# A change to a kernel

A Trainium2 kernel in raw Bass. Each change is traced through the code before it is run; then its result is given, and at the end why.

## The inputs

From the reference program:

~~~python
kernel_name = 'mk_gnn_preln_d2_gnn_r8_570a43'
~~~

The reference program's inputs, by name, type and shape:

~~~text
x: float32 [6250, 160]
src: int32 [100000]
dst: int32 [100000]
edge_attr_16: float32 [100000, 16]
edge_attr_4: float32 [100000, 4]
node_vec1: float32 [6250, 1]
L0_gnn_wm000: float32 [64, 1, 64]
L0_gnn_wm011: float32 [64, 1, 32]
L0_gnn_wm101: float32 [32, 1, 32]
L0_gnn_wm110: float32 [32, 1, 64]
L0_gnn_lm0: float32 [64, 64]
L0_gnn_lm1: float32 [32, 32]
L0_gnn_wu000: float32 [64, 64, 64]
L0_gnn_wu011: float32 [64, 32, 32]
L0_gnn_wu101: float32 [32, 64, 32]
L0_gnn_wu110: float32 [32, 32, 64]
L0_gnn_lu0: float32 [64, 64]
L0_gnn_lu1: float32 [32, 32]
L1_gnn_W_ss: float32 [64, 64]
L1_gnn_W_sv: float32 [64, 32]
L1_gnn_W_vs: float32 [32, 32]
L1_gnn_W_vv: float32 [32, 64]
L1_gnn_W_rad: float32 [160, 16]
L1_gnn_b_rad: float32 [160]
L1_gnn_L_s: float32 [64, 64]
L1_gnn_L_v: float32 [32, 32]
~~~

## The kernel

This version passes the check below. Parts that the changes do not touch are left out, as marked.

~~~python
from contextlib import ExitStack
import concourse.bass as bass
from concourse import mybir
import numpy as np
P = 128
N, E = 6250, 100000
F, S, V = 160, 64, 32
NB = -(-N // P)
NBE = NB + NB % 2
NN = NB * P
EC = -(-E // P)
EN = EC * P
SW = 2 * P
W = (EN + NB * (SW - 1)) // SW
W = -(-W // 20) * 20
Q = -(-W // P)
R0, R1 = 8, 32
RZ = R1 + V
CH = 17
PIECES = EC // CH
assert PIECES * CH == EC and PIECES % 2 == 0
EARLY = 10
A0 = F + 6 * V + F
RH = 3 * V + F
XU = 3 * V + A0
TM = S + 3 * V + 3 * V
TW = TM + 3 * V
PSLOTS, TSLOTS = 10, 5
PAIRS = W // 2
PTURNS = PAIRS // PSLOTS
# ... lines 31 to 35 left out
assert PTURNS * PSLOTS == PAIRS and PSLOTS % TSLOTS == 0 and PSLOTS % 2 == 0
GZ = 2 * F + 2 * S
KC = A0 // P
HG = -(-NB // 4)
assert KC * P == A0
WB = 0
WT = KC * F
WU = WT + TM + 3 * V
WF = WU + F
WG = WF + 2 * F
W110 = WG + GZ
WC = W110 + 8 * S
WS = WC + V
C_ID, C_TRI, C_ONE, C_IOTA, C_WIN = 0, P, 2 * P, 3 * P, 4 * P
# ... lines 50 to 52 left out
def program(nc, xin, rec0, rec1, key0, key1, wsmall, wscale, wbig, const, out):
    f32, i32 = mybir.dt.float32, mybir.dt.int32
    ALU, ACT, AX = mybir.AluOpType, mybir.ActivationFunctionType, mybir.AxisListType
    ds = bass.ds
    ctx = ExitStack()
    with ctx:
        ctx.enter_context(nc.allow_non_contiguous_dma(reason="short tables"))
        def sb(name, shape, dt=f32):
            return ctx.enter_context(nc.sbuf_tensor(name, shape, dt))
        def sem(name):
# ... lines 63 to 69 stand in the diff
        baseD = [nc.dram_tensor(f"bases{l}", [1, Q * P], f32).ap() for l in range(2)]
        acc = sb("acc", [P, NB * A0])
        acc1 = acc[:, 0:NB * F]
        hS = sb("hS", [P, NB, F])
        RW = (TSLOTS * XU + 2 * P) * 4
        room = sb("room", [P, RW])
        ws = sb("ws", [P, WS])
# ... lines 77 to 80 left out
        srec = sb("srec", [P, 2, CH * R1], i32)
        spos = sb("spos", [P, 2, CH], i32)
        keyp = sb("keyp", [P, TSLOTS, 4])
        tab = sb("tab", [P, LEAD + W], i32)
        ps = ctx.enter_context(nc.psum_tensor("ps", [P, 8, 512], f32))
        ident, tri, ones, iota = (cst[:, c:c + P] for c in (C_ID, C_TRI, C_ONE, C_IOTA))
        at = [0]
# ... lines 88 to 95 left out
        dummy = [early(DUM * r).bitcast(i32) for r in (R0, R1)]
# ... lines 97 to 107 left out
        pos_ready, pos_stored = sem("pos_ready"), sem("pos_stored")
# ... lines 109 to 118 left out
        piece = [[sem(f"piece{l}{h}") for h in range(2)] for l in range(2)]
        sent = [[sem(f"sent{l}{h}") for h in range(2)] for l in range(2)]
# ... lines 121 to 128 left out
        added = [sem(f"added{l}") for l in range(2)]
        added_first = [sem(f"added_first{l}") for l in range(2)]
        attr_in, attr_t, attr_c, gate_mm, gate_done = sem("attr_in"), sem("attr_t"), sem("attr_c"), sem("gate_mm"), sem("gate_done")
        rwz_clear = sem("rwz_clear")
        e_mul, z_sum, v_add, s_add, msg = sem("e_mul"), sem("z_sum"), sem("v_add"), sem("s_add"), sem("msg")
        wbig_in, u_x_in = sem("wbig_in"), sem("u_x_in")
        agg_c, agg_t, agg_t_sb, agg_mm, agg_sb = sem("agg_c"), sem("agg_t"), sem("agg_t_sb"), sem("agg_mm"), sem("agg_sb")
        h_t, h_t_sb, z1_mm, z1_used = sem("h_t"), sem("h_t_sb"), sem("z1_mm"), sem("z1_used")
        u_norm, u_fin, g_made = sem("u_norm"), sem("u_fin"), sem("g_made")
        w000_scaled = sem("w000_scaled")
        z0_prod, z0_t, z0_t_sb, z0_mm = sem("z0_prod"), sem("z0_t"), sem("z0_t_sb"), sem("z0_mm")
# ... lines 140 to 150 stand in the diff
        at[0] = 0
        def part(words):
            at[0] += words
            assert at[0] <= RW
            return room[:, at[0] - words:at[0]]
        at[0] = 0
# ... lines 157 to 168 left out
        u0s = part(P)
        x1b = [part(3 * V) for _ in range(2)]
        cT = [acc[:, A0:A0 + 512], part(512)]
        o1, o1s = acc[:, 0:12 * V], acc[:, 12 * V:15 * V]
        st6, mv, jk = (acc[:, 15 * V + o:15 * V + o + k] for o, k in ((0, 6), (8, 4), (12, 1)))
        rwf = rwz.rearrange("p s c r -> p (s c r)")
# ... lines 175 to 182 stand in the diff
            assert at[0] <= NB * A0
            return acc[:, at[0] - words:at[0]]
        tb = late(TSLOTS * 4 * TW).rearrange("p (s c f) -> p s c f", s=TSLOTS, c=4)
        oh1 = late(TSLOTS * 4 * P).rearrange("p (s c f) -> p s c f", s=TSLOTS, c=4)
        sc = late(2 * 4 * F).rearrange("p (s c f) -> p s c f", s=2, c=4)
        mg = late(2 * 4 * F).rearrange("p (s c f) -> p s c f", s=2, c=4)
        gt = late(2 * 4 * F).rearrange("p (s c f) -> p s c f", s=2, c=4)
        mq = late(2 * 4 * 6 * V).rearrange("p (s c f) -> p s c f", s=2, c=4)
        azt = late(2 * 2 * P).rearrange("p (s f) -> p s f", s=2)
# ... lines 192 to 209 stand in the diff
            with loop(eng, 1, PTURNS - 1) as it:
                for s in range(PSLOTS):
                    one(it, s)
            for s in range(PSLOTS):
                one(PTURNS - 1, s)
        def at_least(eng, sem, value):
            if not isinstance(value, int) or value > 0:
                eng.wait_ge(sem, value)
        def pairs(eng, node):
            node(0, 0, first=True)
            node(1, 1)
            with loop(eng, 1, (NB - 1) // 2) as i:
# ... lines 222 to 226 left out
        def store_positions(sp, l, part):
            lo, hi = ((0, EARLY * CH), (EARLY * CH, EC))[part]
            sp.wait_ge(pos_ready, 2 * l + part + 1)
            sp.dma_start(posD[l][:, lo:hi], posi[:, lo:hi].bitcast(i32)).then_inc(pos_stored, 16)
        def fill(eng, l):
            eng.wait_ge(dummy_ready, l + 1)
            r = (R0, R1)[l]
            eng.dma_start(eD[l].rearrange("(p n m) r -> p n (m r)", p=P, m=DUM),
                          dummy[l].rearrange("p (o f) -> p o f", o=1).to_broadcast((P, FILLS, DUM * r))).then_inc(filled[l], 16)
        def send(sp, part):
            def one(j, h, first):
                k = j * 2 + h
                if not first:
                    sp.wait_ge(sent[0][h], j * (16 * CH))
                sp.dma_start(spos[:, h, :], posD[0][:, ds(k * CH, CH)]).then_inc(piece[0][h], 16)
                sp.dma_start(srec[:, h, 0:CH * R0], rec0[:, ds(k * (CH * R0), CH * R0)]).then_inc(piece[0][h], 16)
            sp.wait_ge(pos_stored, 16 * (part + 1))
# ... lines 244 to 246 left out
            with loop(sp, *((1, EARLY // 2), (EARLY // 2, PIECES // 2))[part]) as j:
                for h in range(2):
                    one(j, h, False)
        def load_tables(sp, l):
            sp.wait_ge(tabs_stored, 32 * (l + 1))
            if l == 1:
                sp.wait_ge(added[0], PAIRS)
# ... lines 254 to 256 left out
            for h in range(2):
                sp.wait_ge(sent[l][h], 16 * CH * (PIECES // 2))
        def records(sp, l, rw, used):
            def one(it, h):
                at_least(sp, used, it * PSLOTS + (h - 1) * HALF)
                sp.dma_start(rw[:, h * HALF:(h + 1) * HALF, :, :].rearrange("p s (w c) r -> p (s w) (c r)", w=2),
                             eD[l][ds((it * 2 + h) * (HALF * 2 * SW), HALF * 2 * SW), :].rearrange("(q p c) r -> p q (c r)", p=P, c=2)
# ... lines 264 to 266 left out
            with loop(sp, 1, PTURNS) as it:
                for h in range(2):
                    one(it, h)
        def nodes_io(sp):
            def rows(b):
                sp.wait_ge(t_sb, b + 1)
                sp.dma_start(tD[ds(b * P, P), :], tS).then_inc(u_t_out, 16)
            def one(b, first):
                if not first:
                    sp.wait_ge(y_done, b)
# ... lines 277 to 284 stand in the diff
            rows(NB - 1)
        @block.sync
        def _(sp):
            sp.dma_start(keys.bitcast(i32), key0).then_inc(in_key[0], 16)
            sp.dma_start(cst[:, :], const).then_inc(in_c, 16)
            fill(sp, 0)
            sp.dma_start(xs, xin.rearrange("(b p) f -> p b f", p=P)).then_inc(in_x, 16)
            sp.dma_start(ws[:, :], wsmall).then_inc(in_ws, 16)
# ... lines 293 to 304 left out
            store_tables(1)
            load_tables(sp, 0)
            records(sp, 0, rw0, summed[0])
            sp.wait_ge(summed[0], PAIRS)
            sp.dma_start(room[:, 0:S * S // 2 + V * V], wbig).then_inc(wbig_in, 16)
            nodes_io(sp)
# ... lines 311 to 329 stand in the diff
                    pool.wait_ge(piece[l][h], (j + 1) * 32)
                    pool.sem_inc(pool_go, 1)
                    for k in range(CH):
                        nc.gpsimd.indirect_dma_start(
# ... lines 334 to 350 stand in the diff
                        one(j - 1, 1)
                        fetch(j, 1, False)
                        one(j, 0)
                    one(PIECES // 2 - 1, 1)
                    for h in range(2):
                        pool.wait_ge(sent[l][h], 16 * CH * (PIECES // 2))
                else:
                    with loop(pool, 0, PIECES // 2) as j:
                        for h in range(2):
                            one(j, h)
            def rows_of(table, dst, idx, done):
                nc.gpsimd.indirect_dma_start(out=dst, out_offset=None, in_=table,
                                             in_offset=bass.IndirectOffsetOnAxis(ap=idx, axis=0)).then_inc(done, 16)
            def gather0(it, s):
# ... lines 365 to 367 left out
                at_least(pool, summed[0], q - TSLOTS + 1)
# ... lines 369 to 371 left out
            def gather1(it, s):
                q = it * PSLOTS + s
                if s % HALF == 0:
                    pool.wait_ge(rec_in[1][s // HALF], (it + 1) * 16)
                at_least(pool, v_add, q - TSLOTS + 1)
                pool.sem_inc(pool_go, 1)
                for c in range(4):
# ... lines 379 to 390 stand in the diff
            v = nc.vector
            class Steps:
                def __init__(self, s, start=0):
                    self.s, self.n, self.start = s, 0, start
                def inc(self, ins):
                    self.n += 1
# ... lines 397 to 401 left out
            for l, r in ((0, R0), (1, R1)):
                c.link(v.memset(dummy[l], 0))
                v.memset(dummy[l].rearrange("p (m r) -> p m r", r=r)[:, :, 1:2], 2 * NN).then_inc(dummy_ready, 1)
            def ranks(l):
                dve.wait_ge(in_key[l], 16)
                if l:
                    dve.wait_ge(pos_stored, 32)
# ... lines 409 to 412 left out
                for b in range(NBE):
                    dve.wait_ge(dv_cnt[l], b + 1)
                    v.tensor_scalar(eq[0], blkf, iota[:, ds(b, 1)], 0.0, ALU.is_equal, ALU.add,
                                    accum_out=cnt[:, ds(b, 1)]).then_inc(dv_cnt[l], 1)
# ... lines 417 to 422 left out
                c.link(v.tensor_scalar(nwin, tot, float(SW - 1), None, ALU.add))
# ... lines 424 to 426 left out
                c.link(v.tensor_tensor_scan(wend, ones[:, 0:NBE], nwin, 0.0, ALU.mult, ALU.add))
                c.link(v.tensor_tensor(exc, wend, nwin, ALU.subtract))
                c.link(v.tensor_scalar(exc, exc, float(SW), -1.0, ALU.mult, ALU.add))
                c.link(v.tensor_tensor(off, exc, ps[:, 0, 0:NBE], ALU.add))
                steps = 1
                for part, (lo, hi) in enumerate(((0, EARLY * CH), (EARLY * CH, EC))):
# ... lines 433 to 435 left out
                    for j in range(NBE // 2):
                        for h in range(2):
# ... lines 438 to 440 left out
                            v.tensor_tensor_scan(run[h][:, 0:m], ones[:, 0:1].to_broadcast((P, m)), eq[h][:, 0:m],
                                                 off[:, ds(b, 1)], ALU.mult, ALU.add).then_inc(dv_rank[l], 1)
                            dve.wait_ge(dv_rank[l], k + 1)
                            v.tensor_scalar(eq[1 - h][:, 0:m], blkf[:, lo:hi], iota[:, ds(b + 1, 1)], None,
                                            ALU.is_equal).then_inc(dv_rank[l], 1)
                            v.copy_predicated(rank[:, lo:hi], eq[h][:, 0:m].bitcast(i32), run[h][:, 0:m]).then_inc(dv_rank[l], 1)
                            if part == 0:
                                v.tensor_copy(off[:, ds(b, 1)], run[h][:, m - 1:m]).then_inc(dv_rank[l], 1)
# ... lines 449 to 452 left out
                for q in range(Q):
                    i = cst[:, C_WIN + q:C_WIN + q + 1]
                    c.link(v.tensor_scalar(mask[:, 0:NB], wend[:, 0:NB], i, None, ALU.is_le))
                    c.link(v.tensor_reduce(wb_[:, q:q + 1], mask[:, 0:NB], AX.X, ALU.add))
# ... lines 457 to 463 left out
            c.link(v.tensor_tensor(ws[:, :], ws[:, :], scl, ALU.mult))
            dve.wait_ge(in_x, 16)
            for b in range(NB):
                v.bn_stats(stats[:, ds(b, 1), :].rearrange("p b s -> p (b s)"),
                           xs[:, ds(b, 1), :].rearrange("p b s -> p (b s)")).then_inc(dv_bn, 1)
            dve.wait_ge(dv_bn, NB)
            me, mo, ve, vo = (stats[:, :, k:k + 1].rearrange("p b s -> p (b s)") for k in (1, 4, 2, 5))
            c.link(v.tensor_tensor(mean, me, mo, ALU.add))
# ... lines 472 to 474 left out
            c.link(v.tensor_tensor(var, ve, vo, ALU.add))
            c.link(v.tensor_scalar(var, var, 1.0 / F, EPS, ALU.mult, ALU.add))
            v.tensor_tensor(var, var, tmpn, ALU.add).then_inc(var_ready, 1)
# ... lines 478 to 481 left out
            c.link(v.tensor_tensor(hS[:, :, :], xs, over(mean), ALU.subtract))
            c.link(v.tensor_tensor(hS[:, :, :], hS[:, :, :], over(rstd), ALU.mult))
            v.tensor_scalar(hS[:, :, :], hS[:, :, :], 0.0, None, ALU.max).then_inc(h_ready, 1)
            ranks(1)
            dve.wait_ge(pos_stored, 64)
# ... lines 487 to 494 left out
            def one_hot(dst, key, n):
                return v.tensor_tensor(dst, iota.rearrange("p (o f) -> p o f", o=1).to_broadcast((P, n, P)),
                                       key.rearrange("p (c o) -> p c o", o=1).to_broadcast((P, n, P)), ALU.is_equal)
            def blocks_of(pair, n):
                _, numbers = nc.values_load_multi_w_load_instructions(
                    tab[0:1, ds(pair * 2 + LEAD, 2 * n)], engines=(mybir.EngineType.DVE,), min_val=0, max_val=NB - 1,
                    skip_runtime_bounds_check_because="the table's numbers are clamped to NB - 1 where they are made")
                return numbers
            def add0(q, s, w, block):
                if w == 0:
                    dve.wait_ge(summed[0], q + 1)
                    at_least(dve, added[0], q)
                else:
                    dve.wait_ge(added_first[0], q + 1)
                a = acc[:, ds(block * A0, A0)]
                v.tensor_tensor(a, a, ps[:, 2 * (s % 2) + w, :], ALU.add).then_inc((added_first, added)[w][0], 1)
            numbers0 = [None] * HALF
            def edges0(it, s):
                q, t5 = it * PSLOTS + s, s % TSLOTS
                behind = not (isinstance(it, int) and it == 0 and s == 0)
# ... lines 515 to 521 left out
                if behind:
# ... lines 523 to 525 left out
                if behind:
                    add0(q - 1, s - 1, 1, numbers0[t5][1])
            pair_turns(dve, edges0)
            last_two = blocks_of(PAIRS - 1, 1)
            for w in range(2):
                add0(PAIRS - 1, PSLOTS - 1, w, last_two[w])
            dve.wait_ge(added[0], PAIRS)
            dve.wait_ge(wbig_in, 16)
            v.tensor_scalar(w000, w000, 5120.0 ** -0.5, None, ALU.mult).then_inc(w000_scaled, 1)
            U_DVE, U_FIN = 5, 7
            def finish(b, k, first=False):
                po = ps[:, 7, 0:F]
                if k == 0:
                    dve.wait_ge(u_x_in, (b + 1) * 16)
                    v.tensor_tensor(xb, xb, hS[:, ds(b, 1), :].rearrange("p b f -> p (b f)"), ALU.add).then_inc(u_fin, 1)
# ... lines 541 to 547 stand in the diff
                                           o1s.rearrange("p (k w) -> p k w", k=3), 1.0 / 64,
                                           po[:, S:F].rearrange("p (k w) -> p k w", k=3), ALU.mult, ALU.add).then_inc(u_fin, 1)
                    dve.wait_ge(u_fin, b * U_FIN + 1)
                    v.tensor_tensor(y[:, 0:S], po[:, 0:S], xb[:, 0:S], ALU.add).then_inc(u_fin, 1)
                elif k == 2:
                    dve.wait_ge(u_fin, b * U_FIN + 3)
                    v.tensor_tensor(y[:, S:F], y[:, S:F], xb[:, S:F], ALU.add).then_inc(y_done, 1)
                elif k == 3:
                    dve.wait_ge(y_done, b + 1)
# ... lines 557 to 562 left out
                elif k == 5:
                    dve.wait_ge(u_fin, b * U_FIN + 7)
                    v.tensor_scalar(mv[:, 2:3], mv[:, 1:2], EPS, None, ALU.add).then_inc(u_var, 1)
            def normalised(b, k):
# ... lines 567 to 569 left out
                elif k == 1:
                    dve.wait_ge(u_norm, b * 2 + 1)
                    v.tensor_scalar(hb, y, mv[:, 0:1], mv[:, 3:4], ALU.subtract, ALU.mult).then_inc(u_norm, 1)
                else:
                    dve.wait_ge(u_norm, b * 2 + 2)
                    v.tensor_scalar(hb, hb, 0.0, None, ALU.max).then_inc(h2_done, 1)
            def node(b, p, first=False):
# ... lines 577 to 581 left out
                def z0_product(j):
# ... lines 583 to 586 left out
                    v.tensor_tensor(pz[:, 512 * (j % 3):512 * (j % 3) + 512].rearrange("p (u v) -> p u v", v=S),
                                    hS[:, ds(b, 1), 8 * j:8 * j + 8].rearrange("p b (u o) -> p (b u) o", o=1).to_broadcast((P, 8, S)),
# ... lines 589 to 599 left out
                def g_sum(half):
                    dve.wait_ge(g_made, b * 2 + half + 1)
                    v.tensor_tensor(pz[:, 0:512], pz[:, 0:512], pz[:, 512:1024], ALU.add).then_inc(g_done, 1)
# ... lines 603 to 611 left out
                def out1_sum(u):
                    dve.wait_ge(z1_used, b * 4 + u + 1)
                    n.inc(v.tensor_reduce(o1[:, u * 3 * V:(u + 1) * 3 * V], mb.rearrange("p (c j) -> p c j", j=16), AX.X, ALU.add))
                def behind(part, k):
                    if not first:
                        part(b - 1, k)
                dve.wait_ge(agg_sb, b + 1)
                g_product(0)
                behind(finish, 0)
                g_sum(0)
                out1(0)
                if not first:
                    finish(b - 1, 1, isinstance(b, int) and b == 1)
                out1_sum(0)
                behind(finish, 2)
                g_product(1)
                behind(finish, 3)
                g_sum(1)
                out1(1)
                behind(finish, 4)
                out1_sum(1)
                behind(finish, 5)
                z0_product(0)
                z0_product(1)
                behind(normalised, 0)
                out1(2)
                behind(normalised, 1)
                z0_product(2)
                behind(normalised, 2)
# ... lines 641 to 648 left out
                if not first:
                    dve.wait_ge(y_done, b)
                after(4)
                n.inc(v.tensor_reduce(o1s, o1.rearrange("p (u c) -> p c u", u=4), AX.X, ALU.add))
                assert n.n == U_DVE, n.n
            pairs(dve, node)
            for k in range(6):
                finish(NB - 1, k)
# ... lines 657 to 663 stand in the diff
                if w == 0:
                    dve.wait_ge(summed[1], q + 1)
                    at_least(dve, added[1], q)
                else:
                    dve.wait_ge(added_first[1], q + 1)
                a = acc1[:, ds(block * F, F)]
                v.tensor_tensor(a, a, ps[:, 4 + s % 2, w * F:w * F + F], ALU.add).then_inc((added_first, added)[w][1], 1)
            def vectors(q, s):
                t2 = s % 2
                dve.wait_ge(scaled[1], q + 1)
                v.tensor_tensor(mg[:, t2, :, S:F], mq[:, t2, :, 0:3 * V], sc[:, t2, :, S:F], ALU.add).then_inc(v_add, 1)
            def scalars(q, s):
                t2 = s % 2
                dve.wait_ge(gate_done, q + 1)
                v.tensor_tensor(mg[:, t2, :, 0:S].rearrange("p (w c) u -> p w c u", w=2),
                                ps[:, 2 * t2:2 * t2 + 2, 2 * F:GZ].rearrange("p w (c u) -> p w c u", c=2),
                                sc[:, t2, :, 0:S].rearrange("p (w c) u -> p w c u", w=2), ALU.add).then_inc(s_add, 1)
# ... lines 681 to 684 left out
            def edges1(it, s):
                q, t2, t5 = it * PSLOTS + s, s % 2, s % TSLOTS
                start = isinstance(it, int) and it == 0
# ... lines 688 to 692 left out
                at_least(dve, v_add, q - 1)
# ... lines 694 to 698 left out
                at_least(dve, attr_t, q - 1)
                v.tensor_reduce(rwz[:, t2, :, R1:RZ], mq[:, t2, :, 3 * V:6 * V].rearrange("p c (v d) -> p c v d", d=3),
                                AX.X, ALU.add).then_inc(z_sum, 1)
# ... lines 702 to 711 left out
            last_six = blocks_of(PAIRS - 3, 3)
            for k in (3, 2, 1):
                for w in range(2):
                    add1(PAIRS - k, PSLOTS - k, w, last_six[2 * (3 - k) + w])
                if k == 3:
                    vectors(PAIRS - 1, PSLOTS - 1)
# ... lines 718 to 737 stand in the diff
            fill(act, 1)
            act.wait_ge(var_ready, 1)
            a.activation(tmpn, var, ACT.Sqrt).then_inc(std_ready, 1)
            act.wait_ge(pos_ready, 1)
            act.dma_start(keys.bitcast(i32), key1).then_inc(in_key[1], 16)
            act.wait_ge(h_ready, 1)
            rows = hD.rearrange("(b p) f -> p b f", p=P)
            act.dma_start(rows[:, :, 3 * V:6 * V], hS[:, :, S:F]).then_inc(h_stored, 16)
            act.dma_start(rows[:, :, 6 * V:RH], hS[:, :, 0:S]).then_inc(h_stored, 16)
            for g in range(HG):
                n = min(4, NB - 4 * g)
                act.wait_ge(x0_t, g + 1)
                at_least(act, c_mm, g - 1)
                a.activation(x0T[g % 2][0:S, 0:n * P], ps[0:S, 1 + g % 2, 0:n * P], ACT.Copy).then_inc(x0_t_sb, 1)
                act.wait_ge(c_mm, g + 1)
                a.activation(hC[:, 4 * g:4 * g + n, :].rearrange("p b (w k) -> p b w k", k=3),
                             ps[:, 3 + g % 2, 0:n * V].rearrange("p (b w o) -> p b w o", b=n, o=1).to_broadcast((P, n, V, 3)),
                             ACT.Copy).then_inc(c_sb, 1)
            act.wait_ge(c_sb, HG)
            act.dma_start(rows[:, :, 0:3 * V], hC).then_inc(h_stored, 16)
            def dist(it, s):
# ... lines 759 to 761 left out
                at_least(act, built[0], q - TSLOTS + 1)
                for w in range(2):
                    last = a.activation(keyp[:, t5, 2 * w:2 * w + 2], rw0[:, s, 2 * w:2 * w + 2, 1:2].rearrange("p c o -> p (c o)"),
                                        ACT.Identity, bias=base[:, ds(q * 2 + w, 1)])
                last.then_inc(key_done[0], 1)
                act.wait_ge(row_in[0][t5], (it * (PSLOTS // TSLOTS) + s // TSLOTS + 1) * 64)
                for c in range(4):
                    last = a.activation(xu[:, t5, c, RH + 6 * V:XU], xu[:, t5, c, 3 * V:RH], ACT.Copy,
                                        scale=rw0[:, s, c, 5:6].bitcast(f32))
                last.then_inc(scaled[0], 1)
            act.wait_ge(tab_in, 48)
            pair_turns(act, dist)
            def copy_sums(b, first=False):
                h = hS[:, ds(b, 1), :].rearrange("p b f -> p (b f)")
# ... lines 776 to 778 left out
                a.activation(ab, acc[:, ds(b * A0, A0)], ACT.Copy).then_inc(agg_c, 1)
                a.activation(cat[:, S:2 * S], h[:, 0:S], ACT.Copy)
                act.wait_ge(agg_t, b + 1)
                a.activation(aT, ps[:, 5, :], ACT.Copy).then_inc(agg_t_sb, 1)
            def copy_aggregates(b, p, first=False):
                act.wait_ge(agg_mm, b + 1)
                a.activation(cat[:, 0:S], ps[:, 5, 0:S], ACT.Copy)
# ... lines 786 to 788 left out
                h = hS[:, ds(b, 1), :].rearrange("p b f -> p (b f)")
                a.activation(x1b[p].rearrange("p (k u) -> p u k", k=3), h[:, S:F].rearrange("p (u k) -> p u k", k=3), ACT.Copy)
                a.activation(aS[p], ps[:, 5, 0:F], ACT.Copy).then_inc(agg_sb, 1)
            def copy_factors(b, p):
                act.wait_ge(h_t, b + 1)
                a.activation(catT[p], ps[:, 6, 0:P], ACT.Copy)
                a.activation(x1T[p][0:3 * V, :], ps[0:3 * V, 6, P:2 * P], ACT.Copy).then_inc(h_t_sb, 1)
            def std(b):
                act.wait_ge(u_var, b + 1)
                a.activation(mv[:, 2:3], mv[:, 2:3], ACT.Sqrt).then_inc(u_std, 1)
            def copy_h2(b):
# ... lines 800 to 811 stand in the diff
                def g_copy(half):
                    act.wait_ge(g_t, b * 2 + half + 1)
                    if not first:
                        act.wait_ge(z0_mm, b * 8)
                    a.activation(gT[:, half * 512:half * 512 + 512], ps[:, 4, :], ACT.Copy).then_inc(g_t_sb, 1)
                def z0_copy(j):
# ... lines 818 to 820 left out
                    a.activation(cT[j % 2], ps[:, 2 + j % 2, :], ACT.Copy).then_inc(z0_t_sb, 1)
                if not last:
                    copy_sums(b + 1)
                g_copy(0)
                if not last:
                    copy_aggregates(b + 1, 1 - p, first)
                g_copy(1)
                if not last:
# ... lines 829 to 833 left out
                for j in range(8):
# ... lines 835 to 837 left out
                    if j == 5 and not first:
                        copy_rows(b - 1, isinstance(b, int) and b == 1)
                copy_halves(b, first)
            def copy_halves(b, first=False):
# ... lines 842 to 844 left out
                a.activation(u0s, ps[:, 4, 0:P], ACT.Copy).then_inc(u0_c, 1)
            act.wait_ge(added[0], PAIRS)
# ... lines 847 to 853 left out
            def attributes(it, s):
# ... lines 855 to 857 left out
                at_least(act, attr_t, q - 1)
                a.activation(rwz[:, t2, :, 6:23], rw1[:, s, :, 6:23].bitcast(f32), ACT.Copy).then_inc(attr_in, 1)
                at_least(act, built[1], q - TSLOTS + 1)
                for w in range(2):
                    last = a.activation(keyp[:, t5, 2 * w:2 * w + 2], rw1[:, s, 2 * w:2 * w + 2, 1:2].rearrange("p c o -> p (c o)"),
                                        ACT.Identity, bias=base[:, ds(q * 2 + w, 1)])
                last.then_inc(key_done[1], 1)
            def scales(it, s):
                q, t2, t5 = it * PSLOTS + s, s % 2, s % TSLOTS
                act.wait_ge(row_in[1][t5], (it * (PSLOTS // TSLOTS) + s // TSLOTS + 1) * 64)
                at_least(act, s_add, q - 1)
                for c in range(4):
                    last = a.activation(sc[:, t2, c, :], tb[:, t5, c, 0:F], ACT.Copy, scale=rw1[:, s, c, 2:3].bitcast(f32))
                last.then_inc(scaled[1], 1)
            def edges1(it, s):
                q, t2 = it * PSLOTS + s, s % 2
                more = not (isinstance(it, int) and it == PTURNS - 1 and s == PSLOTS - 1)
                ahead = it + (s + 1) // PSLOTS, (s + 1) % PSLOTS
                act.wait_ge(attr_t, q + 1)
                at_least(act, gate_mm, q - 1)
                a.activation(azt[:, t2, :], ps[:, 6 + t2, 0:2 * P], ACT.Copy).then_inc(attr_c, 1)
                if more:
                    attributes(*ahead)
                act.wait_ge(gate_mm, q + 1)
                at_least(act, msg, q - 1)
                a.activation(gt[:, t2, :, :].rearrange("p (w c) f -> p w (c f)", w=2), ps[:, 2 * t2:2 * t2 + 2, 0:2 * F],
                             ACT.Sigmoid).then_inc(gate_done, 1)
                if more:
                    scales(*ahead)
            act.wait_ge(tab_in, 96)
            act.wait_ge(rwz_clear, 1)
# ... lines 889 to 900 stand in the diff
            def flip(dst, src):
                return t.matmul(dst, src, ident, start=True, stop=True)
            def turn(dst, src):
                return t.transpose(dst, src, ident)
            pe.wait_ge(in_c, 16)
            def offsets(l):
# ... lines 907 to 912 left out
            def x0_flips(g):
                at_least(pe, x0_t_sb, g - 1)
                for b in range(4 * g, min(4 * g + 4, NB)):
                    last = flip(ps[0:S, 1 + g % 2, (b - 4 * g) * P:(b - 4 * g + 1) * P], hS[:, b, 0:S])
                last.then_inc(x0_t, 1)
            def c_rows(g):
                pe.wait_ge(x0_t_sb, g + 1)
                at_least(pe, c_sb, g - 1)
                for k in range(min(4, NB - 4 * g)):
                    last = t.matmul(ps[:, 3 + g % 2, k * V:(k + 1) * V], x0T[g % 2][0:S, k * P:(k + 1) * P], ws[0:S, WC:WC + V],
                                    start=True, stop=True)
                last.then_inc(c_mm, 1)
            x0_flips(0)
            for g in range(HG):
                if g + 1 < HG:
# ... lines 928 to 930 left out
            def sums(it, s):
# ... lines 932 to 934 left out
                at_least(pe, added[0], q - 1)
                for w in range(2):
                    for cc in range(2):
                        last = t.matmul(ps[:, 2 * (s % 2) + w, :], oh[:, s % 2, 2 * w + cc, :], xu[:, t5, 2 * w + cc, 3 * V:XU],
                                        start=(cc == 0), stop=(cc == 1))
                last.then_inc(summed[0], 1)
            pair_turns(pe, sums)
            pe.wait_ge(added[0], PAIRS)
            pe.wait_ge(wbig_in, 16)
            def sums_t(b):
                pe.wait_ge(agg_c, b + 1)
                for k in range(KC):
                    last = turn(ps[:, 5, k * P:k * P + P], ab[:, k * P:k * P + P])
                last.then_inc(agg_t, 1)
            def aggregate(b):
                pe.wait_ge(agg_t_sb, b + 1)
                for k in range(KC):
                    last = t.matmul(ps[:, 5, 0:F], aT[:, k * P:(k + 1) * P], ws[:, WB + k * F:WB + (k + 1) * F],
                                    start=(k == 0), stop=(k == KC - 1))
                last.then_inc(agg_mm, 1)
            def factors_t(b, p):
                pe.wait_ge(agg_sb, b + 1)
                turn(ps[:, 6, 0:P], cat)
                turn(ps[0:3 * V, 6, P:2 * P], x1b[p]).then_inc(h_t, 1)
            def h2_flips(b):
                pe.wait_ge(h2_done, b + 1)
                turn(ps[:, 5, 0:P], hb[:, 0:P])
                turn(ps[0:V, 5, P:2 * P], hb[:, P:F]).then_inc(h2_t, 1)
# ... lines 963 to 969 stand in the diff
                lo = (S, 0)[u % 2]
                t.matmul(ps[:, u % 2, :], catT[p][lo:lo + S, :], w1x1[lo:lo + S, (u // 2) * 512:(u // 2) * 512 + 512],
                         start=True, stop=True).then_inc(z1_mm, 1)
            def halves(b):
                pe.wait_ge(u0_c, b + 1)
                t.matmul(ps[:, 7, 0:S], u0s, cst[:, C_PAIR:C_PAIR + S], start=False, stop=True).then_inc(u0_mm, 1)
            def node(b, p, first=False):
                last_block = isinstance(b, int) and b == NB - 1
                def g_turned(half):
# ... lines 979 to 981 left out
                    for c in range(4):
                        for k in (0, 2):
                            last = t.matmul(ps[:, 4, c * P:c * P + P], pz[:, k * 512 + c * P:k * 512 + c * P + P], ident,
                                            start=(k == 0), stop=(k == 2))
                    last.then_inc(g_t, 1)
                def z0_turned(j):
# ... lines 988 to 990 left out
                    for c in range(4):
                        last = turn(ps[:, 2 + j % 2, c * P:c * P + P], pz[:, 512 * (j % 3) + c * P:512 * (j % 3) + c * P + P])
                    last.then_inc(z0_t, 1)
                def z0_product(j):
                    pe.wait_ge(z0_t_sb, b * 8 + j + 1)
                    for c in range(4):
                        m = j * 4 + c
                        h = m % 2 * S
                        last = t.matmul(ps[h:h + S, 4, 0:P], w000[:, m * S:(m + 1) * S], cT[j % 2][:, c * P:c * P + P],
                                        start=False, stop=(m >= 30))
                    last.then_inc(z0_mm, 1)
                if not last_block:
                    if not first and not (isinstance(b, int) and b == 1):
                        pe.wait_ge(t_sb, b - 1)
# ... lines 1005 to 1013 left out
                else:
                    pe.wait_ge(t_sb, b - 1)
# ... lines 1016 to 1020 left out
                if not first:
                    pe.wait_ge(y_done, b)
                t.matmul(ps[:, 7, S:F], x1T[p][0:3 * V, :], ws[0:3 * V, WU + S:WU + F], start=True, stop=True)
                t.matmul(ps[:, 7, 0:S], catT[p][S:P, :], ws[S:P, WU:WU + S], start=True, stop=False)
                pe.wait_ge(g_t_sb, b * 2 + 2)
                for k in range(8):
                    h = k % 2 * S
                    t.matmul(ps[h:h + S, 4, 0:P], ws[:, W110 + k * S:W110 + (k + 1) * S], gT[:, k * P:(k + 1) * P],
# ... lines 1029 to 1053 left out
            pe.wait_ge(t_sb, NB - 1)
            h2_flips(NB - 1)
            rows(NB - 1)
            def sums1(q, s):
                pe.wait_ge(msg, q + 1)
                at_least(pe, added[1], q - 1)
                for w in range(2):
                    for cc in range(2):
                        last = t.matmul(ps[:, 4 + s % 2, w * F:w * F + F], oh1[:, s % TSLOTS, 2 * w + cc, :], mg[:, s % 2, 2 * w + cc, :],
                                        start=(cc == 0), stop=(cc == 1))
                last.then_inc(summed[1], 1)
            def edges1(it, s):
                q, t2 = it * PSLOTS + s, s % 2
                start = isinstance(it, int) and it == 0
# ... lines 1068 to 1071 left out
                at_least(pe, attr_c, q - 1)
                for w in range(2):
                    last = flip(ps[:, 6 + t2, w * P:(w + 1) * P], rwz[:, t2, 2 * w:2 * w + 2, :].rearrange("p c r -> p (c r)"))
                last.then_inc(attr_t, 1)
                pe.wait_ge(attr_c, q + 1)
                at_least(pe, s_add, q - 1)
                for w in range(2):
                    last = t.matmul(ps[:, 2 * t2 + w, 0:GZ], azt[:, t2, w * P:(w + 1) * P], ws[:, WG:WG + GZ], start=True, stop=True)
                last.then_inc(gate_mm, 1)
            pe.wait_ge(t_sb, NB)
# ... lines 1082 to 1099 stand in the diff
    c[:, C_ID:C_ID + P] = np.eye(P)
    c[:, C_TRI:C_TRI + P] = np.triu(np.ones((P, P)), 1)
    c[:, C_ONE:C_ONE + P] = 1.0
    c[:, C_IOTA:C_IOTA + P] = np.arange(P)
    c[:, C_WIN:C_WIN + Q] = np.arange(Q * P).reshape(Q, P).T
    c[:, C_PAIR:C_PAIR + S] = np.tile(np.eye(S), (P // S, 1))
    return c
def place(ws, w000, w011, w101, w110, lm0, lm1, m000, m011, m101, m110, lu0, lu1, ss, sv, vs, vv, rad, bias, ls, lv, one_c=None):
# ... lines 1108 to 1112 left out
        at = S + k * V
# ... lines 1114 to 1117 left out
    ws[0:S, WC:WC + V] = m011
    for k in range(KC):
        ws[:, WB + k * F:WB + (k + 1) * F] = full[k * P:(k + 1) * P]
    def two(at, m, n):
        ws[:, at:at + n] = m[0:P]
        ws[0:V, at + n:at + 2 * n] = m[P:F]
    t = np.zeros((F, TM), np.float32)
# ... lines 1125 to 1128 left out
    ws[:, WT:WT + TM] = t[0:P]
    ws[0:V, WT + TM:WT + TM + 3 * V] = t[P:F, S:F]
    for c in range(2):
        ws[c * RZ + R1:(c + 1) * RZ, WG + 2 * F + c * S:WG + 2 * F + (c + 1) * S] = vv
    u = np.zeros((F, F), np.float32)
    u[0:S, 0:S] = lu0
    f = np.zeros((F, F), np.float32)
    f[0:S, 0:S] = ls
    for k in range(3):
        u[S + k * V:S + (k + 1) * V, S + k * V:S + (k + 1) * V] = lu1
        f[S + k::3, S + k::3] = lv
# ... lines 1140 to 1145 stand in the diff
    for c in range(8):
        ws[:, W110 + c * S:W110 + (c + 1) * S] = w110[c * P:(c + 1) * P]
def kernel(**inputs):
    import numpy as _np
    import concourse.bacc as _bacc
    from concourse import mybir as _mybir
    from concourse.bass_utils import run_bass_kernel_spmd as _run
    g = {k: _np.asarray(a) for k, a in inputs.items()}
    one = lambda shape, value: _np.full(shape, value, _np.float32)
    x = _np.zeros((NN, F), _np.float32)
    x[0:N] = g["x"]
    src = _np.full((EN,), NN - 1, _np.int32)
    dst = _np.full((EN,), NN - 1, _np.int32)
    src[0:E], dst[0:E] = g["src"], g["dst"]
    rec1 = _np.zeros((EN, R1), _np.int32)
    rec1[:, 0], rec1[:, 1] = src, dst
    rec1[0:E, 2:6] = g["edge_attr_4"].view(_np.int32)
    rec1[0:E, 6:22] = g["edge_attr_16"].view(_np.int32)
    rec1[:, 22] = _np.ones((EN,), _np.float32).view(_np.int32)
    rec0 = _np.zeros((EN, R0), _np.int32)
    rec0[:, 0], rec0[:, 1] = dst, src
# ... lines 1167 to 1183 left out
    arrays = {"x": x, "rec0": rec0.reshape(P, EC * R0), "rec1": rec1.reshape(P, EC * R1), "key0": src.reshape(P, EC),
              "key1": dst.reshape(P, EC), "wsmall": wsmall, "wscale": wscale, "wbig": wbig, "const": constants()}
    nc = _bacc.Bacc("TRN2", target_bir_lowering=False, num_devices=1)
    args = [nc.dram_tensor(f"in_{n}", arrays[n].shape, _mybir.dt.from_np(arrays[n].dtype), kind="ExternalInput").ap()
            for n in _ORDER]
    o = nc.dram_tensor("out_0", (NN, F), _mybir.dt.float32, kind="ExternalOutput").ap()
# ... lines 1190 to 1192 left out
~~~

## The check

Each version is built for the chip and then run in the instruction-level simulator with its race detector on. The run must end, and the outputs must be finite and agree with the reference within bounds. A version can fail by a data race, a semaphore race, a deadlock, NaN or inf, wrong values, a read of memory that it has not written, or a refusal by the build. The simulator fills memory that was never written with NaN and refuses most reads of bytes that still belong to an earlier tile.

## Change 1, to the kernel above

~~~diff
--- before.py
+++ after.py
@@ -63,7 +63,6 @@
             return ctx.enter_context(nc.semaphore(name))
         hD = nc.dram_tensor("h_rows", [NN, RH], f32).ap()
         tD = nc.dram_tensor("t_rows", [NN, TW], f32).ap()
-        x2D = nc.dram_tensor("x2_rows", [NN, F], f32).ap()
         posD = [nc.dram_tensor(f"pos{l}", [P, EC], i32).ap() for l in range(2)]
         eD = [nc.dram_tensor(f"sorted{l}", [W * SW, r], i32).ap() for l, r in ((0, R0), (1, R1))]
         tabD = [nc.dram_tensor(f"windows{l}", [1, Q * P], i32).ap() for l in range(2)]
@@ -140,11 +139,10 @@
         u0_c, u0_mm = sem("u0_c"), sem("u0_mm")
         g_done, g_t, g_t_sb = sem("g_done"), sem("g_t"), sem("g_t_sb")
         y_done, u_var, u_std, h2_done = sem("y_done"), sem("u_var"), sem("u_std"), sem("h2_done")
-        h2_kept, h2_t, h2_t_sb, t_mm, t_sb = sem("h2_kept"), sem("h2_t"), sem("h2_t_sb"), sem("t_mm"), sem("t_sb")
+        h2_t, h2_t_sb, t_mm, t_sb = sem("h2_t"), sem("h2_t_sb"), sem("t_mm"), sem("t_sb")
         u_dve = sem("u_dve")
-        u_t_out, u_x2_out = sem("u_t_out"), sem("u_x2_out")
-        f_x_in = [sem(f"f_x_in{p}") for p in range(2)]
-        f_add, f_t, f_t_sb, f_mm = sem("f_add"), sem("f_t"), sem("f_t_sb"), sem("f_mm")
+        u_t_out = sem("u_t_out")
+        f_t, f_t_sb, f_mm = sem("f_t"), sem("f_t_sb"), sem("f_mm")
         f_done, f_out = sem("f_done"), [sem(f"f_out{p}") for p in range(2)]
         xu = room[:, 0:TSLOTS * 4 * XU].rearrange("p (s c f) -> p s c f", s=TSLOTS, c=4)
         oh = room[:, TSLOTS * 4 * XU:RW].rearrange("p (s c f) -> p s c f", s=2, c=4)
@@ -175,8 +173,7 @@
         hT, hb = rwf[:, 0:2 * P], rwf[:, 2 * P:2 * P + F]
         xb = rw0.rearrange("p s c r -> p (s c r)").bitcast(f32)[:, 0:F]
         tS = base[:, 0:TW]
-        fh, fT, fo, fx = ([room[:, (2 * k + p) * 256:(2 * k + p) * 256 + n] for p in range(2)]
-                          for k, n in ((0, F), (1, 2 * P), (2, F), (3, F)))
+        fT, fo = ([room[:, (2 * k + p) * 640:(2 * k + p + 1) * 640] for p in range(2)] for k in range(2))
         at[0] = NB * F
         def late(words):
             at[0] += words
@@ -192,18 +189,6 @@
         rw1 = late(PSLOTS * 4 * R1).bitcast(i32).rearrange("p (s c r) -> p s c r", s=PSLOTS, c=4)
         def loop(eng, n0, n1):
             return eng.Fori(n0, n1)
-        def output_pairs(eng, ahead, behind):
-            ahead(0, 0, 0)
-            ahead(1, 1, 0)
-            behind(0, 0, 0)
-            with loop(eng, 1, (NB - 1) // 2) as i:
-                ahead(i * 2, 0, i)
-                behind(i * 2 - 1, 1, i - 1)
-                ahead(i * 2 + 1, 1, i)
-                behind(i * 2, 0, i)
-            ahead(NB - 1, 0, NB // 2)
-            behind(NB - 2, 1, NB // 2 - 1)
-            behind(NB - 1, 0, NB // 2)
         def pair_turns(eng, one):
             for s in range(PSLOTS):
                 one(0, s)
@@ -277,8 +262,6 @@
                 sp.dma_start(xb, xin[ds(b * P, P), :]).then_inc(u_x_in, 16)
                 if not first:
                     rows(b - 1)
-                sp.wait_ge(y_done, b + 1)
-                sp.dma_start(x2D[ds(b * P, P), :], y).then_inc(u_x2_out, 16)
             one(0, True)
             with loop(sp, 1, NB) as b:
                 one(b, False)
@@ -311,19 +294,21 @@
             sp.wait_ge(u_t_out, 16 * NB)
             load_tables(sp, 1)
             records(sp, 1, rw1, v_add)
-            sp.wait_ge(u_x2_out, 16 * NB)
-            def load(b, p, i):
-                at_least(sp, f_done, b - 1)
-                sp.dma_start(fx[p], x2D[ds(b * P, P), :]).then_inc(f_x_in[p], 16)
-            def store(b, p, i):
-                sp.wait_ge(f_done, b + 1)
-                sp.dma_start(out[ds(b * P, P), :], fo[p]).then_inc(f_out[p], 16)
-            sp.wait_ge(added[1], PAIRS)
-            output_pairs(sp, load, store)
-            sp.wait_ge(f_out[0], 16 * (NB - NB // 2))
-            sp.wait_ge(f_out[1], 16 * (NB // 2))
+            for g in range(HG):
+                b, n = 4 * g, min(4, NB - 4 * g)
+                sp.wait_ge(f_done, g + 1)
+                sp.dma_start(out[b * P:(b + n) * P, :].rearrange("(b p) f -> p b f", p=P),
+                             fo[g % 2][:, 0:n * F].rearrange("p (b f) -> p b f", f=F)).then_inc(f_out[g % 2], 16)
+            sp.wait_ge(f_out[0], 16 * (HG - HG // 2))
+            sp.wait_ge(f_out[1], 16 * (HG // 2))
         @block.gpsimd
         def _(pool):
+            def fetch(j, h, first):
+                k = j * 2 + h
+                if not first:
+                    pool.wait_ge(sent[1][h], j * (16 * CH))
+                pool.dma_start(spos[:, h, :], posD[1][:, ds(k * CH, CH)]).then_inc(piece[1][h], 16)
+                pool.dma_start(srec[:, h, 0:CH * R1], rec1[:, ds(k * (CH * R1), CH * R1)]).then_inc(piece[1][h], 16)
             def scatter(l, load):
                 r = (R0, R1)[l]
                 def one(j, h):
@@ -334,17 +319,6 @@
                             out=eD[l], out_offset=bass.IndirectOffsetOnAxis(ap=spos[:, h, k:k + 1], axis=0),
                             in_=srec[:, h, k * r:(k + 1) * r], in_offset=None).then_inc(sent[l][h], 16)
                 if load:
-                    def fetch(j, h, first):
-                        k = j * 2 + h
-                        if not first:
-                            pool.wait_ge(sent[l][h], j * (16 * CH))
-                        pool.dma_start(spos[:, h, :], posD[l][:, ds(k * CH, CH)]).then_inc(piece[l][h], 16)
-                        pool.dma_start(srec[:, h, 0:CH * r], rec1[:, ds(k * (CH * r), CH * r)]).then_inc(piece[l][h], 16)
-                    pool.wait_ge(pos_stored, 64)
-                    for h in range(2):
-                        pool.wait_ge(sent[0][h], 16 * CH * (PIECES // 2))
-                    fetch(0, 0, True)
-                    fetch(0, 1, True)
                     one(0, 0)
                     with loop(pool, 1, PIECES // 2) as j:
                         fetch(j, 0, False)
@@ -379,12 +353,15 @@
                     rows_of(tD, tb[:, s % TSLOTS, c, :], rw1[:, s, c, 0:1], row_in[1][s % TSLOTS])
             pool.wait_ge(filled[0], 16)
             scatter(0, False)
+            pool.wait_ge(pos_stored, 64)
+            for h in range(2):
+                pool.wait_ge(sent[0][h], 16 * CH * (PIECES // 2))
+                fetch(0, h, True)
             pool.wait_ge(h_stored, 48)
             pair_turns(pool, gather0)
             pool.wait_ge(filled[1], 16)
             scatter(1, True)
             pool.wait_ge(u_t_out, 16 * NB)
-            pool.wait_ge(u_x2_out, 16 * NB)
             pair_turns(pool, gather1)
         @block.vector
         def _(dve):
@@ -541,7 +518,7 @@
                 elif k == 1:
                     dve.wait_ge(u0_mm, b + 1)
                     if not first:
-                        dve.wait_ge(u_x2_out, b * 16)
+                        dve.wait_ge(t_mm, b)
                         dve.wait_ge(h2_done, b)
                     dve.wait_ge(u_dve, b * U_DVE + 5)
                     v.scalar_tensor_tensor(y[:, S:F].rearrange("p (w k) -> p k w", k=3),
@@ -657,7 +634,7 @@
             for k in range(3):
                 normalised(NB - 1, k)
             dve.wait_ge(tab_in, 96)
-            dve.wait_ge(h2_kept, NB)
+            dve.wait_ge(t_sb, NB)
             v.memset(rwz[:, :, :, :], 0.0).then_inc(rwz_clear, 1)
             c.link(v.memset(acc1, 0.0))
             def add1(q, s, w, block):
@@ -718,20 +695,15 @@
                     scalars(PAIRS - 1, PSLOTS - 1)
                     messages(PAIRS - 1, PSLOTS - 1)
             dve.wait_ge(added[1], PAIRS)
-            def total(b, p, i):
-                dve.wait_ge(f_mm, b + 1)
-                dve.wait_ge(f_x_in[p], i * 16 + 16)
-                at_least(dve, f_out[p], i * 16)
-                v.tensor_tensor(fo[p], ps[:, 6 + p, 0:F], fx[p], ALU.add).then_inc(f_done, 1)
-            def sum_h(b, p):
-                at_least(dve, f_t, b - 1)
-                v.tensor_tensor(fh[p], acc1[:, ds(b * F, F)], hS[:, ds(b, 1), :].rearrange("p b f -> p (b f)"),
-                                ALU.add).then_inc(f_add, 1)
-            def next_sum(b, p, i):
-                if not (isinstance(b, int) and b == NB - 1):
-                    sum_h(b + 1, 1 - p)
-            sum_h(0, 0)
-            output_pairs(dve, next_sum, total)
+            for g in range(HG):
+                b, n = 4 * g, min(4, NB - 4 * g)
+                dve.wait_ge(f_mm, g + 1)
+                at_least(dve, f_out[g % 2], g // 2 * 16)
+                for h in range((n + 1) // 2):
+                    m = min(2, n - 2 * h)
+                    last = v.tensor_tensor(fo[g % 2][:, 2 * h * F:(2 * h + m) * F], ps[:, 4 + 2 * (g % 2) + h, 0:m * F],
+                                           hS[:, b + 2 * h:b + 2 * h + m, :].rearrange("p b f -> p (b f)"), ALU.add)
+                last.then_inc(f_done, 1)
         @block.scalar
         def _(act):
             a = nc.scalar
@@ -800,12 +772,12 @@
                 act.wait_ge(h2_t, b + 1)
                 a.activation(hT[:, 0:P], ps[:, 5, 0:P], ACT.Copy)
                 a.activation(hT[0:V, P:2 * P], ps[0:V, 5, P:2 * P], ACT.Copy).then_inc(h2_t_sb, 1)
-                a.activation(hS[:, ds(b, 1), :].rearrange("p b f -> p (b f)"), hb, ACT.Copy).then_inc(h2_kept, 1)
             def copy_rows(b, first=False):
                 act.wait_ge(t_mm, b + 1)
                 if not first:
                     act.wait_ge(u_t_out, b * 16)
                 a.activation(tS[:, TM:TW], hb[:, S:F], ACT.Copy)
+                a.activation(hS[:, ds(b, 1), :].rearrange("p b f -> p (b f)"), ps[:, 6, TM:TM + F], ACT.Copy)
                 a.activation(tS[:, 0:TM], ps[:, 6, 0:TM], ACT.Copy).then_inc(t_sb, 1)
             def node(b, p, first=False):
                 last = isinstance(b, int) and b == NB - 1
@@ -889,12 +861,12 @@
             attributes(0, 0)
             scales(0, 0)
             pair_turns(act, edges1)
-            def sum_t(b, p, i):
-                act.wait_ge(f_t, b + 1)
-                at_least(act, f_mm, b - 1)
-                a.activation(fT[p][:, 0:P], ps[:, 4 + p, 0:P], ACT.Copy)
-                a.activation(fT[p][0:V, P:2 * P], ps[0:V, 4 + p, P:2 * P], ACT.Copy).then_inc(f_t_sb, 1)
-            output_pairs(act, sum_t, lambda b, p, i: None)
+            for g in range(HG):
+                n = min(4, NB - 4 * g)
+                act.wait_ge(f_t, g + 1)
+                at_least(act, f_mm, g - 1)
+                a.activation(fT[g % 2][:, 0:n * P], ps[:, 2 * (g % 2), 0:n * P], ACT.Copy)
+                a.activation(fT[g % 2][0:n * V, 4 * P:5 * P], ps[0:n * V, 2 * (g % 2) + 1, 0:P], ACT.Copy).then_inc(f_t_sb, 1)
         @block.tensor
         def _(pe):
             t = nc.tensor
@@ -963,7 +935,11 @@
             def rows(b):
                 pe.wait_ge(h2_t_sb, b + 1)
                 t.matmul(ps[:, 6, 0:TM], hT[:, 0:P], ws[:, WT:WT + TM], start=True, stop=False)
-                t.matmul(ps[:, 6, S:F], hT[0:V, P:2 * P], ws[0:V, WT + TM:WT + TM + 3 * V], start=False, stop=True).then_inc(t_mm, 1)
+                t.matmul(ps[:, 6, S:F], hT[0:V, P:2 * P], ws[0:V, WT + TM:WT + TM + 3 * V], start=False, stop=True)
+                x2 = ps[:, 6, TM:TM + F]
+                t.matmul(x2, ident, y, start=True, stop=False)
+                t.matmul(x2, hT[:, 0:P], ws[:, WF:WF + F], start=False, stop=False)
+                t.matmul(x2, hT[0:V, P:2 * P], ws[0:V, WF + F:WF + 2 * F], start=False, stop=True).then_inc(t_mm, 1)
             def z1(b, p, u, first=False):
                 if not first:
                     pe.wait_ge(z1_used, b * 4 + u - 1)
@@ -1082,18 +1058,31 @@
             pair_turns(pe, edges1)
             for k in (2, 1):
                 sums1(PAIRS - k, PSLOTS - k)
-            def product(b, p, i):
-                pe.wait_ge(f_t_sb, b + 1)
-                at_least(pe, f_done, b - 1)
-                t.matmul(ps[:, 6 + p, 0:F], fT[p][:, 0:P], ws[:, WF:WF + F], start=True, stop=False)
-                t.matmul(ps[:, 6 + p, 0:F], fT[p][0:V, P:2 * P], ws[0:V, WF + F:WF + 2 * F], start=False, stop=True).then_inc(f_mm, 1)
-            def sum_t(b, p, i):
-                pe.wait_ge(f_add, b + 1)
-                at_least(pe, f_t_sb, b - 1)
-                flip(ps[:, 4 + p, 0:P], fh[p][:, 0:P])
-                flip(ps[0:V, 4 + p, P:2 * P], fh[p][:, P:F]).then_inc(f_t, 1)
-            pe.wait_ge(gate_done, PAIRS)
-            output_pairs(pe, sum_t, product)
+            def sums_flipped(g):
+                n = min(4, NB - 4 * g)
+                a4 = acc1[:, 4 * g * F:(4 * g + n) * F].rearrange("p (b f) -> p b f", f=F)
+                at_least(pe, f_t_sb, g - 1)
+                for k in range(n):
+                    flip(ps[:, 2 * (g % 2), k * P:(k + 1) * P], a4[:, k, 0:P])
+                for k in range(n):
+                    last = flip(ps[k * V:(k + 1) * V, 2 * (g % 2) + 1, 0:P], a4[:, k, P:F])
+                last.then_inc(f_t, 1)
+            def outputs(g):
+                n = min(4, NB - 4 * g)
+                pe.wait_ge(f_t_sb, g + 1)
+                at_least(pe, f_done, g - 1)
+                for k in range(n):
+                    dst = ps[:, 4 + 2 * (g % 2) + k // 2, k % 2 * F:(k % 2 + 1) * F]
+                    t.matmul(dst, fT[g % 2][:, k * P:(k + 1) * P], ws[:, WF:WF + F], start=True, stop=False)
+                    last = t.matmul(dst, fT[g % 2][k * V:(k + 1) * V, 4 * P:5 * P], ws[k * V:(k + 1) * V, WF + F:WF + 2 * F],
+                                    start=False, stop=True)
+                last.then_inc(f_mm, 1)
+            pe.wait_ge(added[1], PAIRS)
+            sums_flipped(0)
+            for g in range(HG):
+                if g + 1 < HG:
+                    sums_flipped(g + 1)
+                outputs(g)
 _ORDER = ["x", "rec0", "rec1", "key0", "key1", "wsmall", "wscale", "wbig", "const"]
 def constants():
     c = np.zeros((P, CW), np.float32)
@@ -1140,6 +1129,8 @@
     ws[S:P, WU:WU + S] = u[0:S, 0:S]
     ws[0:3 * V, WU + S:WU + F] = u[S:F, S:F]
     two(WF, f, F)
+    for k in range(1, 4):
+        ws[k * V:(k + 1) * V, WF + F:WF + 2 * F] = f[P:F]
     for c in range(2):
         ws[c * RZ + 6:c * RZ + 22, WG + c * F:WG + (c + 1) * F] = rad.T
         ws[c * RZ + 22, WG + c * F:WG + (c + 1) * F] = bias
~~~

### Trace

1. Inventory, in diff order.
- DRAM `x2D` goes; semaphores `h2_kept`, `u_x2_out`, `f_x_in`, `f_add` go.
- `fh`, `fx` go; `fT`, `fo` become two 640-word slots each in `room`; `output_pairs` goes.
- SP: no x2 store; the final stores become 13 groups on `f_done`, `f_out`.
- Pool: `fetch` moves out of `scatter`; the first two layer-1 fetches run before `gather0`; the `u_x2_out` wait goes.
- DVE: `finish` k=1 waits on `t_mm`; the `rwz` memset waits on `t_sb`; the final total adds `hS` to banks 4 to 7.
- ACT: `hS[b]` is now written in `copy_rows` from bank 6, columns TM:TM+F; the final copies are grouped.
- PE: `rows` gains three matmuls reading `y`; final `sums_flipped`, `outputs`.
- Host: `ws` rows 32 to 127 at WF+F get copies of `f[P:F]`.

2. Algebra. Before: out = x2 + (acc1 + h2)·WF. Now `hS[b]` = y + h2·WF and out = acc1·WF + `hS`. `t.matmul(x2, ident, y, ...)` gives y, and the next two add hT.T·WF over K=128 and K=32. The two forms agree.

3. Bank 6 in `rows`. F=160, S=64, V=32, so TM=256 and x2 covers columns 256 to 415, inside 512. Does the second `start=True` harm the first group? It clears bits over the bank, not data (the Trainium skill, PSUM page); the group on 0:TM has already had its last matmul, so its values stay. The two later x2 matmuls find bits set on their own columns and add.

4. Who orders `y` for PE? `rows(b)` waits `h2_t_sb` b+1, from ACT after `h2_t` b+1, from PE after `h2_done` b+1, which DVE raises in `normalised` k=2, after `y_done` b+1. So y is complete. For the overwrite, `finish` block b, k=1 waits `t_mm` b, meaning `rows(b-1)` has ended, and `t_mm` now sits on the last x2 matmul. Block 0 skips it through `first`; block 1 waits 1. k=2 follows k=1 in order.

5. Could that new wait lock up? Take block 5: DVE runs `finish(5,1)` in node 6 and needs `rows(4)`. It also needs `u0_mm` 6, which follows ACT's `copy_halves(5)` at the end of ACT node 5, issued after `copy_rows(4)` at j==5, which itself waited `t_mm` 5. The old wait therefore already implies the new one. At the end, `finish(48,1)` wants `t_mm` 48; the tail of PE holds only `rows(48)`, so `rows(47)` is in node 48 and depends on `normalised(47)` in DVE node 48. No cycle.

6. `hS` moved write. In the node passes, the old `hS[b]` readers are `z0_product` in node b, ACT's `copy_sums`/`copy_aggregates` of b earlier, and `finish(b,0)`, whose result feeds y. All precede `h2_done` b+1, hence `t_mm` b+1. In `copy_rows` the write precedes the instruction carrying `t_sb`, and ACT is strict FIFO. The reuse of bank 6 by `factors_t` already awaited `t_sb`, raised after both ACT reads.

7. `hb`, with `h2_kept` removed: `copy_rows(b)` reads it; `normalised(b+1,1)` overwrites it in DVE node b+2. Between them stands `u0_mm` b+2 in `finish(b+1,1)`, which follows `copy_halves(b+1)` on ACT, after `copy_rows(b)` in node b+1. Ordered. For the memset of `rwz`, `dve.wait_ge(t_sb, NB)` covers ACT's `hb` reads and, through `t_mm`, PE's reads of `hT`. The same wait gives DVE the final `hS`.

8. SP without the x2 store: `one(b)` waits `y_done` b, loads `xb`, then stores rows b-1 after `t_sb` b. `xb` of b-1 was last read in k=2, which raised `y_done` b. No wait is left on a removed name in the printed lines. Pool's removed wait is covered: `u_t_out` 16·49 implies `t_sb` 49, hence all PE reads of y.

9. Moved fetches. EC=782, 46 pieces, 23 per half. Pool waits `pos_stored` 64 (four stores of 16) and then `sent[0][h]` 16·17·23 before refilling `spos[:, h]` and `srec[:, h]`, so scatter 0 has finished reading. `piece[1][h]` reaches 32, which `one(0,h)` expects; the loop's `fetch(1,0)` waits `sent[1][0]` 272. Does `pos_stored` 64 need `gather0`? It comes from `ranks(1)`, which DVE runs and then awaits with `dve.wait_ge(pos_stored, 64)` before `edges0`. SP's exact place for `store_positions(1, ...)` is left out, but since DVE waits there before consuming any gathered row, it cannot lie behind progress of the gathers. `spos` and `srec` are separate `sb` tensors; hidden aliases are not shown.

10. Host copies. `ws` columns WF+F to WF+2F end at WG, so nothing overlaps. `place` writes `f[P:F]`, shape 32×160, into rows 32, 64, 96. The `wscale` construction is left out; `place` has the scale-like arguments (`one_c`), and a table made by it receives the copies as well.

11. Space and banks at the end. `room` has (5·608+256)·4 = 13184 words; the slots use 2560. Flips go to banks 0,1 or 2,3; outputs to 4,5 or 6,7. PE waits `added[1]` PAIRS: every gate bank was read by ACT before `gate_done`, awaited in `scalars`, before messages, sums and adds; banks 4 and 5 were read by those adds; 6 and 7 were read before `attr_c`, awaited by PE. acc1 is final too.

12. Group trips, 13 groups, the last n=1. PE: flip 0, flip 1, out 0, flip 2 (waits `f_t_sb` 1), out 1, flip 3 (2), out 2 (waits `f_done` 1). ACT g=2 waits `f_mm` 1, so `fT[0]` is free. DVE g=2 waits `f_out[0]` 16. At g=6 PE waits `f_done` 5 and DVE waits `f_out[0]` 48, three earlier even stores. g=12 uses one block: ACT copies 32 partitions, DVE runs one add of 160. SP ends on 112 and 96: seven even and six odd groups. Closed.

13. Legality. Flips of 32 columns write partitions 32k, up to 96; the Trainium skill's tensor engine page allows start partitions 0/32/64/96. Each `start=True` there clears only its quadrant of the bank, so neighbours survive. In `outputs`, lhsT and rhs both start at k·32. Does the row-tile warning bite? Blocks 0 and 1 share a bank, but the order is full array, rows 0, full, rows 32; a full-height matmul separates the two row tiles and shares rows with each. Matmuls complete in order. The second `start=True` clears bits for block 0 only after its group has closed. DVE takes one PSUM input and one SBUF input, 320 columns, within a bank.

14. In groups 0 to 11 DVE's first add carries no increment; `f_done` is on the second, and VectorE's queue is strict FIFO, so both halves are written before SP stores.

15. Weighing. No printed line yields a fault. The riskiest new access is PE's read of `y` in `rows`, closed by `dve.wait_ge(t_mm, b)`; after it come the 96-partition tiles, which a builder check might dislike, and the unseen `wscale`. A pass is expected.

Verdict before the run: it passes the check (chance of passing: 82 in 100).

### Result

The version failed with a data race.

~~~text
PsumBankConflict: PSUM bank conflict (core 0): PE WRITE(ps) and the earlier PE WRITE(ps) both use PSUM bank 4, partitions 0-31, and nothing orders them: the earlier instruction is PE instruction #8248 and engine PE is only synchronized with PE instructions through #8238. PSUM collision: two Tensor Engine matmuls from different row tiles (stationary operands at SBUF partitions 0 and 32, tiling mode 32x128) write the same PSUM bank quadrant (partitions 0-127 and 0-127) without ordering. The PE array runs different row tiles of one tiling mode concurrently; on trn2 this is NRT error 1004 (PSUM_COLLISION) at 4 or more fp32 columns per matmul and silently wrong sums at 1-2 columns.
Prior Instruction I-9051 :  PE Matmult out=[dt.float32@ps_set+2048:[[4096, 128], [1, 160]]] in=[dt.float32@ws_set+1312:[[2464, 32], [1, 160]], dt.float32@room_set+512:[[13184, 32], [1, 128]]] start_tensor_calc=False stop_tensor_calc=True tile_size=(32, 128) tile_position=(0, 0) 
Current Instruction I-9053 :  PE Matmult out=[dt.float32@ps_set+2208:[[4096, 128], [1, 160]]] in=[dt.float32@ws_set+80160:[[2464, 32], [1, 160]], dt.float32@room_set+422400:[[13184, 32], [1, 128]]] start_tensor_calc=False stop_tensor_calc=True tile_size=(32, 128) tile_position=(32, 0) 
~~~

## Trying a fix

Two PE writes meet in bank 4. I-9051 is block 0's tail matmul in `outputs`: stationary at partition 0, output at byte 2048, columns 0 to 159. I-9053 is block 1's: stationary at partition 32, output at byte 2208, printed with 32x128 tiles. `k // 2` puts both blocks in one bank, while `k * V` gives them different row tiles. Step 13 relied on the full-height matmul between them and on queue order; for the check, neither orders row tiles. The change's stacked tails in `fT` set this off. Blocks 2 and 3 repeat the slip at partitions 64 and 96. A repair must make the odd block wait until the even block's tail matmul completes. A semaphore on that matmul does so, without moving data or using more of `room`. No other printed bank pair has it.

~~~diff
--- before.py
+++ after.py
@@ -143,5 +143,5 @@
         u_dve = sem("u_dve")
         u_t_out = sem("u_t_out")
-        f_t, f_t_sb, f_mm = sem("f_t"), sem("f_t_sb"), sem("f_mm")
+        f_t, f_t_sb, f_mm, f_row = sem("f_t"), sem("f_t_sb"), sem("f_mm"), sem("f_row")
         f_done, f_out = sem("f_done"), [sem(f"f_out{p}") for p in range(2)]
         xu = room[:, 0:TSLOTS * 4 * XU].rearrange("p (s c f) -> p s c f", s=TSLOTS, c=4)
@@ -1073,8 +1073,12 @@
                 at_least(pe, f_done, g - 1)
                 for k in range(n):
+                    if k % 2:
+                        pe.wait_ge(f_row, 2 * g + k // 2 + 1)
                     dst = ps[:, 4 + 2 * (g % 2) + k // 2, k % 2 * F:(k % 2 + 1) * F]
                     t.matmul(dst, fT[g % 2][:, k * P:(k + 1) * P], ws[:, WF:WF + F], start=True, stop=False)
                     last = t.matmul(dst, fT[g % 2][k * V:(k + 1) * V, 4 * P:5 * P], ws[k * V:(k + 1) * V, WF + F:WF + 2 * F],
                                     start=False, stop=True)
+                    if k % 2 == 0 and k + 1 < n:
+                        last.then_inc(f_row, 1)
                 last.then_inc(f_mm, 1)
             pe.wait_ge(added[1], PAIRS)
~~~

Each even tail is complete before the odd block starts in its bank. Groups 0 to 11 raise `f_row` twice, so the waits read 2g+1 and 2g+2 and end at 24; group 12 has one block and needs neither. Every increment precedes its wait in PE's queue, so no cycle arises, and the matmul carrying `f_mm` never carries `f_row`. Reuse of a bank two groups later stays behind `f_done`. The new semaphore follows the removal of five. The unseen `wscale` and later checks are the remaining risk. Chance of passing: 88 in 100.

The patched version passed the check.

The run confirms that a wait between the two tails of each bank satisfies the check; the patched version was not run on a chip. The offsets 2048 and 2208 in the message count fp32 elements, not bytes: bank 4 starts at element 4·512, and the second output starts 160 columns later. That the full-height matmul does not order the two tails is shown for the check only. A wait is also not the only possible repair, since two row tiles that write different banks do not meet. The patch cures the fault and keeps the stacked tails. It orders more than the reported pair: `pe.wait_ge(f_row, ...)` also holds the odd block's full-height matmul, where a wait just before its tail would cover the reported pair. That placement was not tried.

## Why change 1 failed

Rule, from the message and the Trainium skill's PSUM page: two matmuls from different row tiles of one tiling mode must not write one bank × quadrant unordered.

Before the change, `product` read `fT[p][0:V, P:2 * P]` for every block, so all 32-row operands of the output shared one row tile.

Chip: unclear. The PSUM page measured error 1004 for such pairs at four or more columns; this order, with a full-height matmul between the two tails, was not run on a chip here.

The trace in hindsight. Step 13 found the exact pair and closed it with "a full-height matmul separates the two row tiles and shares rows with each. Matmuls complete in order." No cited rule says that such a matmul orders its neighbours. In-order completion is not absence of overlap: the tensor engine page shows row tiles starting about 4 ns apart while keeping program order, and the PSUM page leaves synchronising row tiles to software. The printed code was enough: `k * V` as the start partition, `k // 2` in the bank, and the group's one increment on `last` after the loop. The same step's legality test, that starts 0/32/64/96 are allowed, says nothing about concurrency.

Step 15's "No printed line yields a fault" fails for the same reason, and it named the "96-partition tiles" only as a builder risk. Step 1 is loose where it lists "three matmuls reading `y`": only the first of the three reads `y`, and the other two read `hT`; this played no part in the failure. The counts in steps 11 and 12 hold. The patched version passed with the stacked tails and the copies of step 10 in place.

To carry over. When a change moves short-K matmul operands to different start partitions, list row tile and output bank for each matmul. Two row tiles of one tiling mode that write one bank × quadrant need ordering, such as a wait or an explicit drain between them, or must be kept apart, as in different banks; program order, even with a full-height matmul between them, did not satisfy this check.
